# A change to a kernel

A Trainium2 kernel in Tile for eight cores. Each change is traced through the code before it is run; then its result is given, and at the end why.

## The inputs

From the reference program:

~~~python
kernel_name = 'mk_perceiver_d1_seqx_r8_101271'
~~~

The reference program's inputs, by name, type and shape, before any split over the cores:

~~~text
x: bfloat16 [2, 128, 256]
ctx_2048: bfloat16 [2, 2048, 256]
L0_xattn_Wq: bfloat16 [256, 256]
L0_xattn_Wk: bfloat16 [256, 256]
L0_xattn_Wv: bfloat16 [256, 256]
L0_attn_W_qkv: bfloat16 [256, 768]
L0_attn_b_qkv: bfloat16 [768]
L0_attn_W_out: bfloat16 [256, 256]
L0_attn_b_out: bfloat16 [256]
L0_ffn_gate_w: bfloat16 [64, 256]
L0_ffn_w_gate_up: bfloat16 [64, 352, 256]
L0_ffn_w_down: bfloat16 [64, 256, 176]
L0_ffn_ws_gate_up: bfloat16 [704, 256]
L0_ffn_ws_down: bfloat16 [256, 352]
~~~

## The kernel

This version passes the check below.

~~~python
import math
import concourse.bass as bass
from concourse import mybir
from concourse.bass import MemoryType
from concourse.masks import make_identity
from contextlib import ExitStack
BF = mybir.dt.bfloat16
F32 = mybir.dt.float32
ACT = mybir.ActivationFunctionType
ALU = mybir.AluOpType
AX = mybir.AxisListType
ET = mybir.EngineType
HG = ("core_b", "hbm")
ALL8 = ("core_a", "core_b", "hbm")
def input_shard_spec():
    return {
        "x": ("core_a", None, None),
        "ctx_2048": ("core_a", None, None),
        "L0_xattn_Wk": (HG, None),
        "L0_xattn_Wv": (HG, None),
        "L0_attn_W_qkv": (None, HG),
        "L0_attn_b_qkv": (HG,),
        "L0_ffn_w_gate_up": (ALL8, None, None),
        "L0_ffn_w_down": (ALL8, None, None),
        "L0_ffn_ws_down": (None, ALL8),
    }
def bc(ap, axis, n):
    ap = ap.unsqueeze(axis)
    shape = list(ap.shape)
    shape[axis] = n
    return ap.to_broadcast(shape)
def kernel(tc, ins, outs):
    with ExitStack() as es:
        _kernel(tc, ins, outs, es)
def _kernel(tc, ins, outs, es):
    nc = tc.nc
    full = lambda h: h[tuple(slice(None) for _ in h.shape)]
    ins = {n: full(h) for n, h in ins.items()}
    out = full(outs[0])
    x_d, ctx_d = ins["x"], ins["ctx_2048"]
    groups = [list(range(8))]
    cst = es.enter_context(tc.tile_pool(name="cst", bufs=1))
    wrk = es.enter_context(tc.tile_pool(name="wrk", bufs=2))
    region = tc.manual_schedule(engines={ET.PE, ET.Activation, ET.DVE, ET.SP, ET.Pool})
    region.__enter__()
    xs = cst.tile([128, 256], BF, name="xs")
    wkv = cst.tile([128, 2, 128], BF, name="wkv")
    wq = cst.tile([128, 2, 256], BF, name="wq")
    ctxT = cst.tile([128, 2, 2048], BF, name="ctxT")
    starts, chunks = [0, 2, 4, 8, 12], [2, 2, 4, 4, 4]
    def load_ctx(t, n):
        r = slice(t * 128, (t + n) * 128)
        nc.sync.dma_start_transpose(out=ctxT[:, :, r], in_=ctx_d[0, r, :])
    nc.scalar.dma_start(out=wq[:], in_=ins["L0_xattn_Wq"].rearrange("(o p) d -> p o d", p=128))
    nc.scalar.dma_start(out=wkv[:, 1, :], in_=ins["L0_xattn_Wv"].rearrange("r (h d) -> (r h) d", h=2))
    nc.scalar.preload_act_table_set("natural_log_exp_and_others")
    nc.sync.dma_start(out=xs[:], in_=x_d[0])
    nc.sync.dma_start(out=wkv[:, 0, :], in_=ins["L0_xattn_Wk"].rearrange("r (h d) -> (r h) d", h=2))
    load_ctx(0, 4)
    load_ctx(4, 4)
    load_ctx(8, 8)
    ps = es.enter_context(tc.tile_pool(name="ps", bufs=1, space=MemoryType.PSUM))
    cnt = [0, 0, 0]
    def bk(b, shape, dt=F32):
        cnt[0] += 1
        return ps.tile(shape, dt, name=f"b{b}_{cnt[0]}", offset=2048 * b, bufs=1)
    def ps_s():
        cnt[1] += 1
        return bk(2 * ((cnt[1] + 1) % 2), [128, 2, 512])
    def ps_tr(shape, dt=BF):
        cnt[2] += 1
        return bk(4 + cnt[2] % 2, shape, dt)
    def ps_pj(shape):
        return bk(6, shape)
    ones = cst.tile([128, 128], BF, name="ones")
    nc.vector.memset(ones[:], 1.0)
    eps5 = cst.tile([128, 1], F32, name="eps5")
    nc.vector.memset(eps5[:], 1e-5)
    eps6 = cst.tile([128, 1], F32, name="eps6")
    nc.vector.memset(eps6[:], 1e-6)
    qh = cst.tile([128, 544], BF, name="qh")
    nc.vector.memset(qh[:], 0.0)
    pid = nc.vector.partition_id()
    grp = pid % 4
    bat = pid // 4
    idf = cst.tile([128, 128], F32, name="idf")
    make_identity(nc, idf[:])
    idb = cst.tile([128, 128], BF, name="idb")
    nc.vector.tensor_copy(idb[:], idf[:])
    acc = bk(7, [128, 2, 128])
    def warm(n):
        for _ in range(n):
            nc.tensor.matmul(
                acc[:, 0, :], lhsT=ones[:], rhs=ones[:], start=True, stop=True, skip_group_check=True
            )
    warm(22)
    wgu_d = ins["L0_ffn_w_gate_up"]
    guT = cst.tile([128, 2, 2, 1408], BF, name="guT")
    wd = cst.tile([128, 2, 8, 176], BF, name="wd")
    wqkv = cst.tile([128, 2, 192], BF, name="wqkv")
    wout = cst.tile([64, 4, 256], BF, name="wout")
    bout = cst.tile([128, 256], BF, name="bout")
    bqkv = cst.tile([128, 192], BF, name="bqkv")
    gw = cst.tile([64, 256], BF, name="gw")
    sgu = cst.tile([44, 2, 256], BF, name="sgu")
    sd = cst.tile([128, 2, 44], BF, name="sd")
    nc.sync.dma_start(out=wqkv[:], in_=ins["L0_attn_W_qkv"].rearrange("(k p) n -> p k n", p=128))
    dr = es.enter_context(tc.tile_pool(name="dr", bufs=1, space=MemoryType.DRAM))
    gud = dr.tile([2, 8, 176, 256], BF, name="gud")
    for s in range(2):
        nc.sync.dma_start(out=gud[s], in_=wgu_d[:, s * 176 : (s + 1) * 176, :])
    nc.sync.dma_start(out=wout[:], in_=ins["L0_attn_W_out"].rearrange("(g p) n -> p g n", p=64))
    nc.sync.dma_start(out=bqkv[:], in_=ins["L0_attn_b_qkv"].partition_broadcast(128))
    nc.sync.dma_start(out=bout[:], in_=ins["L0_attn_b_out"].partition_broadcast(128))
    nc.sync.dma_start(out=gw[:], in_=ins["L0_ffn_gate_w"])
    for hh in range(2):
        nc.sync.dma_start(
            out=wd[:, hh], in_=ins["L0_ffn_w_down"][:, hh * 128 : (hh + 1) * 128, :].rearrange("e p f -> p e f")
        )
    wsg = ins["L0_ffn_ws_gate_up"].rearrange("(s f) d -> f s d", s=2)
    nc.sync.dma_start(out=sgu[:], in_=wsg[bass.ds(nc.sync.partition_id() * 44, 44), :, :])
    nc.sync.dma_start(out=sd[:], in_=ins["L0_ffn_ws_down"].rearrange("(k p) f -> p k f", p=128))
    for s in range(2):
        nc.sync.dma_start_transpose(out=guT[:, :, s], in_=gud[s].rearrange("e f d -> (e f) d"))
    guv = guT[:].rearrange("p k s (e j i) -> p k s i (e j)", e=8, j=16)
    vaug = cst.tile([128, 16, 8, 32], BF, name="vaug")
    for v in range(4):
        nc.gpsimd.memset(vaug[:, 4 * v : 4 * v + 4, :, 8:9], 1.0)
    qz = cst.tile([128, 4, 512], BF, name="qz")
    nc.gpsimd.memset(qz[:], 0.0)
    vs = cst.tile([128, 4, 17], BF, name="vs")
    mpad = cst.tile([128, 4, 32], BF, name="mpad")
    qk = cst.tile([128, 2, 4, 32], BF, name="qk")
    wc = cst.tile([128, 2, 192], BF, name="wc")
    st1 = wrk.tile([128, 6], F32, name="st1")
    mv1 = wrk.tile([128, 2], F32, name="mv1")
    nc.vector.bn_stats(st1[:], xs[:])
    nc.vector.bn_aggr(mv1[:], st1[:])
    xc = wrk.tile([128, 256], BF, name="xc")
    nc.vector.tensor_scalar(xc[:], xs[:], mv1[:, 0:1], None, op0=ALU.subtract)
    epsq = wrk.tile([128, 1], F32, name="epsq")
    def cp(eng, o, i):
        nc.vector.tensor_copy(o, i) if eng == "v" else nc.scalar.copy(o, i)
    kT = cst.tile([128, 8, 128], BF, name="kT")
    U = [dict() for _ in range(5)]
    def stepB(u, pk, t0=0, t1=9):
        for t in range(t0, min(t1, chunks[u])):
            c = (starts[u] + t) * 128
            for k in range(2):
                nc.tensor.matmul(
                    pk[:, t, :], lhsT=ctxT[:, k, c : c + 128], rhs=wkvT[:, k, :], start=(k == 0), stop=(k == 1)
                )
        U[u]["pk"] = pk
    def kview(t, n, s):
        return t.rearrange("p n (h d s) -> p (n h) d s", h=8, s=2)[:, :, :, s]
    def stepB2(u):
        n = chunks[u]
        kv = wrk.tile([128, 4, 128], BF, name="kv")
        nc.vector.tensor_copy(kv[:, 0:n], U[u]["pk"][:, 0:n])
        U[u]["kv"] = kv
    def stepC(u):
        s, n = starts[u], chunks[u]
        kv = U[u]["kv"][:, 0:n]
        ksq = wrk.tile([128, 32, 8], F32, name="ksq")
        nc.gpsimd.tensor_tensor(ksq[:, 0 : 8 * n], kview(kv, n, 0), kview(kv, n, 0), op=ALU.mult)
        nc.gpsimd.tensor_copy(vaug[:, s : s + n, :, 0:8].rearrange("p n h d -> p (n h) d"), kview(kv, n, 1))
        U[u]["ksq"] = ksq
    def stepD(u):
        n = chunks[u]
        ssk = wrk.tile([128, 32], F32, name="ssk", bufs=5)
        nc.vector.tensor_reduce(ssk[:, 0 : 8 * n], U[u]["ksq"][:, 0 : 8 * n], axis=AX.X, op=ALU.add)
        U[u]["ssk"] = ssk
    def stepE(u):
        m = 8 * chunks[u]
        lnk = wrk.tile([128, 32], F32, name="lnk")
        nc.scalar.activation(lnk[:, 0:m], U[u]["ssk"][:, 0:m], ACT.Ln, bias=eps6[:], scale=0.125)
        rk = wrk.tile([128, 32], F32, name="rk", bufs=5)
        nc.scalar.activation(rk[:, 0:m], lnk[:, 0:m], ACT.Exp, scale=-0.5)
        U[u]["rk"] = rk
    def stepF(u, src):
        m = 8 * chunks[u]
        kh = wrk.tile([128, 32, 8], BF, name="kh", bufs=5)
        nc.vector.tensor_tensor(kh[:, 0:m], src, bc(U[u]["rk"][:, 0:m], 2, 8), op=ALU.mult)
        U[u]["kh"] = kh
    def stepG(u):
        s, n = starts[u], chunks[u]
        pkt = bk(4 if u == 1 else 5, [128, n // 2, 128], BF)
        khf = U[u]["kh"][:].rearrange("p a d -> p (a d)")
        for t in range(n // 2):
            nc.tensor.transpose(pkt[:, t, :], khf[:, t * 128 : (t + 1) * 128], idb[:])
        nc.vector.tensor_copy(kT[:, s // 2 : (s + n) // 2, :], pkt[:])
    def lnk(u):
        m = 8 * chunks[u]
        U[u]["lnk"] = wrk.tile([128, 32], F32, name="lnk")
        nc.scalar.activation(U[u]["lnk"][:, 0:m], U[u]["ssk"][:, 0:m], ACT.Ln, bias=eps6[:], scale=0.125)
    def rk(u):
        m = 8 * chunks[u]
        U[u]["rk"] = wrk.tile([128, 32], F32, name="rk", bufs=5)
        nc.scalar.activation(U[u]["rk"][:, 0:m], U[u]["lnk"][:, 0:m], ACT.Exp, scale=-0.5)
    wqT = cst.tile([128, 2, 2, 32], BF, name="wqT")
    pwq = bk(0, [128, 4, 128], BF)
    for k in range(2):
        for o in range(2):
            nc.tensor.transpose(pwq[:, 2 * k + o, :], wq[:, o, k * 128 : (k + 1) * 128], idb[:])
    p = bk(4, [128, 2, 128], BF)
    for v in range(2):
        nc.tensor.transpose(p[:, v, :], wkv[:, v, :], idb[:])
    pxc = bk(1, [128, 2, 128], BF)
    for k in range(2):
        nc.tensor.transpose(pxc[:, k, :], xc[:, k * 128 : (k + 1) * 128], idb[:])
    warm(4)
    nc.vector.tensor_copy(wqT[:].rearrange("p k o c -> p (k o) c"), pwq[:, :, bass.ds(grp * 32, 32)])
    nc.vector.tensor_scalar(epsq[:], mv1[:, 1:2], 1e-5, 1e-6, op0=ALU.add, op1=ALU.mult)
    xcT = cst.tile([128, 2, 128], BF, name="xcT")
    nc.vector.tensor_copy(xcT[:], pxc[:])
    wkvT = cst.tile([128, 2, 128], BF, name="wkvT")
    nc.scalar.copy(wkvT[:].rearrange("p k (v r) -> p v r k", v=2), p[:].rearrange("p v (r k) -> p v r k", k=2))
    pq = bk(1, [128, 64])
    for k in range(2):
        nc.tensor.matmul(
            pq[:], lhsT=xcT[:, k, :], rhs=wqT[:, k].rearrange("p o c -> p (o c)"), start=(k == 0), stop=(k == 1)
        )
    sq = wrk.tile([128, 64], F32, name="sq")
    nc.scalar.activation(sq[:], pq[:], ACT.Square)
    ssq = wrk.tile([128, 8], F32, name="ssq")
    nc.vector.tensor_reduce(ssq[:], sq[:].rearrange("p (h d) -> p h d", d=8), axis=AX.X, op=ALU.add)
    lnq = wrk.tile([128, 8], F32, name="lnq")
    nc.scalar.activation(lnq[:], ssq[:], ACT.Ln, bias=epsq[:], scale=0.125)
    rq = wrk.tile([128, 8], F32, name="rq")
    pk0 = bk(2, [128, 2, 128])
    stepB(0, pk0)
    pk1 = bk(6, [128, 2, 128])
    stepB(1, pk1)
    def ksqa(u, pk):
        ksq_ = wrk.tile([128, 32, 8], F32, name="ksq")
        nc.scalar.activation(ksq_[:, 0:16], kview(pk[:], 2, 0), ACT.Square)
        U[u]["ksq"] = ksq_
    ksqa(0, pk0)
    nc.scalar.activation(rq[:], lnq[:], ACT.Exp, scale=-0.5)
    ksqa(1, pk1)
    stepD(0)
    pk2 = bk(5, [128, 4, 128])
    stepB(2, pk2)
    lnk(0)
    for c in range(2):
        nc.vector.tensor_tensor(
            qh[:].rearrange("p (h x) -> p h x", x=136)[:, :, 64 * c : 64 * c + 64].rearrange(
                "p h (o y) -> p o h y", o=2
            )[:, :, :, 0:8],
            pq[:].rearrange("p (o h d) -> p o h d", o=2, d=8),
            bc(rq[:].rearrange("p (o h) -> p o h", o=2), 3, 8), op=ALU.mult,
        )
    pqT = [bk(0, [128, 2, 128], BF), bk(3, [128, 2, 128], BF)]
    for c in range(4):
        nc.tensor.transpose(pqT[c // 2][:, c % 2, :], qh[:, 128 * c : 128 * c + 128], idb[:])
    stepD(1)
    rk(0)
    lnk(1)
    qbd = cst.tile([128, 4, 128], BF, name="qbd")
    qbdf = qbd[:].rearrange("p h q -> p (h q)")
    stepF(0, kview(pk0[:], 2, 0))
    nc.scalar.copy(qbd[:, 2:4], pqT[1][:])
    nc.vector.tensor_copy(qbd[:, 0:2], pqT[0][:])
    rk(1)
    pkt0 = bk(1, [128, 128], BF)
    nc.tensor.transpose(pkt0[:], U[0]["kh"][:].rearrange("p a d -> p (a d)")[:, 0:128], idb[:])
    nc.vector.tensor_copy(kT[:, 0, :], pkt0[:])
    nc.scalar.copy(vaug[:, 0:2, :, 0:8].rearrange("p n h d -> p (n h) d"), kview(pk0[:], 2, 1))
    nc.scalar.copy(vaug[:, 2:4, :, 0:8].rearrange("p n h d -> p (n h) d"), kview(pk1[:], 2, 1))
    warm(4)
    stepF(1, kview(pk1[:], 2, 0))
    sps, pts = {}, {}
    def S(t):
        sp = ps_s()
        for j in range(2):
            r = 64 * (t % 2) + 32 * j
            if t < 4:
                nc.tensor.matmul(
                    sp[:, j, :], lhsT=kT[r : r + 32, t // 2, :], rhs=qbdf[r : r + 32, :], start=True, stop=True,
                    tile_position=(r, 0),
                )
            else:
                nc.tensor.matmul(sp[:, j, :], lhsT=kT[:, t // 2, :], rhs=qz[:, r // 32, :], start=True, stop=True)
        sps[t] = sp
    def E(t):
        pt = wrk.tile([128, 2, 4, 128], BF, name="p", bufs=4)
        nc.scalar.activation(pt[:].rearrange("p j h q -> p j (h q)"), sps[t][:], ACT.Exp, scale=float(8 ** -0.5))
        pts[t] = pt
    pv = acc[:, 0, 0:72].rearrange("p (j h d) -> p j h d", j=2, h=4)
    def PV(t):
        for j in range(2):
            for h in range(4):
                nc.tensor.matmul(
                    pv[:, j, h, :], lhsT=pts[t][:, j, h, :], rhs=vaug[:, t, 4 * j + h, 0:9],
                    start=(t == 0 and j == 0 and h == 0), stop=(t == 15), skip_group_check=True,
                )
    wdf = wd[:].rearrange("p h e f -> p h (e f)")
    wdT = cst.tile([128, 12, 256], BF, name="wdT")
    sguT = cst.tile([128, 2, 2, 128], BF, name="sguT")
    gwT = cst.tile([128, 2, 64], BF, name="gwT")
    def trS(p):
        psg = p[:, 0:176].rearrange("p (s k f) -> p s k f", s=2, k=2)
        for s in range(2):
            for k in range(2):
                nc.tensor.transpose(psg[:, s, k, :], sgu[:, s, k * 128 : (k + 1) * 128], idb[0:44, 0:44])
        psd = p[0:44, 256:512].rearrange("p (k h) -> p k h", k=2)
        for k in range(2):
            nc.tensor.transpose(psd[:, k, :], sd[:, k, :], idb[:])
        pgw = p[:, 512:640].rearrange("p (k e) -> p k e", k=2)
        for k in range(2):
            nc.tensor.transpose(pgw[:, k, :], gw[:, k * 128 : (k + 1) * 128], idb[0:64, 0:64])
        nc.scalar.copy(sguT[:, :, :, 0:44], psg)
        nc.scalar.copy(wdT[0:44, 11, :].rearrange("p (k h) -> p k h", k=2), psd)
        nc.scalar.copy(gwT[:], pgw)
    x1 = cst.tile([128, 8, 64], BF, name="x1")
    def stepBh(u, h):
        if h == 0:
            U[u]["pk"] = bk({3: 4, 4: 6}[u], [128, 4, 128])
        stepB(u, U[u]["pk"], 2 * h, 2 * h + 2)
    def stepV(u, eng):
        s, n = starts[u], chunks[u]
        eng.tensor_copy(
            vaug[:, s : s + n, :, 0:8].rearrange("p n h d -> p (n h) d"), kview(U[u]["kv"][:, 0:n], n, 1)
        )
    def stepC2(u):
        n = chunks[u]
        ksq = wrk.tile([128, 32, 8], BF, name="ksqb")
        k_ = kview(U[u]["kv"][:, 0:n], n, 0)
        nc.vector.tensor_tensor(ksq[:, 0 : 8 * n], k_, k_, op=ALU.mult)
        U[u]["ksq"] = ksq
        stepV(u, nc.gpsimd)
    S(0)
    S(1)
    stepG(1)
    for v in range(4):
        nc.gpsimd.tensor_copy(qz[32 * v : 32 * v + 32, v, :], qbdf[32 * v : 32 * v + 32, :])
    region.__exit__(None, None, None)
    nc.gpsimd.memset(sguT[:], 0.0)
    nc.gpsimd.memset(wdT[:, 11, :], 0.0)
    es.enter_context(tc.manual_schedule(engines={ET.PE, ET.Activation, ET.DVE, ET.SP}))
    def ksqr(u):
        ksq = wrk.tile([128, 32, 8], BF, name="ksqb")
        U[u]["kk"] = kk = wrk.tile([128, 32, 8], BF, name="kk")
        nc.vector.tensor_copy(kk[:], kview(U[u]["pk"][:], 4, 0))
        nc.vector.tensor_tensor(ksq[:], kk[:], kk[:], op=ALU.mult)
        U[u]["ksq"] = ksq
        stepD(u)
    def vcopy(u):
        s = starts[u]
        nc.vector.tensor_copy(
            vaug[:, s : s + 4, :, 0:8].rearrange("p n h d -> p (n h) d"), kview(U[u]["pk"][:], 4, 1)
        )
    def sq2():
        ksqr(2)
    ksq4 = lambda: ksqr(4)
    v4 = lambda: vcopy(4)
    def slotF(u):
        stepF(u, kview(U[u]["kv"][:], 4, 0))
    def kvsq(u):
        stepB2(u)
        stepC2(u)
        stepD(u)
    def warm6(n):
        w6 = bk(6, [128, 128])
        for _ in range(n):
            nc.tensor.matmul(w6[:], lhsT=ones[:], rhs=ones[:], start=True, stop=True)
    I32 = mybir.dt.int32
    def newton(u, eng):
        m = 8 * chunks[u]
        a = wrk.tile([128, 32], F32, name="nwa")
        eng.tensor_scalar(a[:, 0:m], U[u]["ssk"][:, 0:m], 0.125, 1e-6, op0=ALU.mult, op1=ALU.add)
        y = wrk.tile([128, 32], F32, name="rk", bufs=5)
        eng.tensor_scalar(
            y[:, 0:m].bitcast(I32), a[:, 0:m].bitcast(I32), -0.5, float(0x5F3759DF), op0=ALU.mult, op1=ALU.add
        )
        yield
        t = wrk.tile([128, 32], F32, name="nwt")
        for _ in range(2):
            eng.tensor_tensor(t[:, 0:m], y[:, 0:m], y[:, 0:m], op=ALU.mult)
            yield
            if eng is nc.vector:
                eng.scalar_tensor_tensor(t[:, 0:m], t[:, 0:m], -0.5, a[:, 0:m], op0=ALU.mult, op1=ALU.mult)
                yield
                eng.scalar_tensor_tensor(y[:, 0:m], t[:, 0:m], 1.5, y[:, 0:m], op0=ALU.add, op1=ALU.mult)
            else:
                eng.tensor_tensor(t[:, 0:m], t[:, 0:m], a[:, 0:m], op=ALU.mult)
                eng.tensor_scalar(t[:, 0:m], t[:, 0:m], -0.5, 1.5, op0=ALU.mult, op1=ALU.add)
                eng.tensor_tensor(y[:, 0:m], t[:, 0:m], y[:, 0:m], op=ALU.mult)
            yield
        U[u]["rk"] = y
    def run(g):
        for _ in g:
            pass
    pre = {}
    mid = {
        0: lambda: (stepBh(3, 0), stepBh(3, 1)),
        1: lambda: (stepF(2, U[2]["kk"][:]), stepG(2)),
    }
    post = {
        0: lambda: (ksqr(2), run(newton(2, nc.vector)), vcopy(2)),
        1: lambda: (ksqr(3), run(newton(3, nc.vector)), vcopy(3)),
        2: lambda: (stepBh(4, 0), stepBh(4, 1)),
        3: lambda: (ksqr(4), run(newton(4, nc.gpsimd)), vcopy(4)),
        5: lambda: (stepF(3, U[3]["kk"][:]), stepG(3)),
        8: lambda: (stepF(4, U[4]["kk"][:]), stepG(4)),
        12: lambda: (center(), consts()),
    }
    def norm_check():
        z = wrk.tile([128, 136], F32, name="z")
        c = 0
        for s_, r_, m in [(U[u]["ssk"], U[u]["rk"], 8 * chunks[u]) for u in range(5)] + [(ssq, rq, 8)]:
            nc.gpsimd.tensor_tensor(z[:, c : c + m], s_[:, 0:m], r_[:, 0:m], op=ALU.mult)
            nc.gpsimd.tensor_tensor(z[:, c : c + m], z[:, c : c + m], r_[:, 0:m], op=ALU.mult)
            c += m
        nc.gpsimd.tensor_scalar(z[:], z[:], 16.0, None, op0=ALU.is_gt)
        nc.gpsimd.tensor_tensor(z[:, 0:8], z[:, 0:8], z[:, 128:136], op=ALU.add)
        for m in (64, 32, 16, 8, 4, 2, 1):
            nc.gpsimd.tensor_tensor(z[:, 0:m], z[:, 0:m], z[:, m : 2 * m], op=ALU.add)
        zm = wrk.tile([1, 1], F32, name="zm")
        nc.gpsimd.tensor_reduce(zm[:], z[:, 0:1], axis=AX.C, op=ALU.add)
        bad = wrk.tile([1, 1], mybir.dt.int32, name="bad")
        nc.gpsimd.tensor_scalar(bad[:], zm[:, 0:1], 0.0, None, op0=ALU.is_gt)
        return nc.values_load(bad[:], engines=[ET.Pool], min_val=0, max_val=1)
    xown = cst.tile([128, 2, 32], BF, name="xown")
    selx = cst.tile([128, 16], BF, name="selx")
    def center():
        pw = bk(6, [128, 192])
        for k in range(2):
            nc.tensor.matmul(pw[:], lhsT=ones[:], rhs=wp[:, k].rearrange("p s c -> p (s c)"), start=(k == 0), stop=(k == 1))
        nc.vector.scalar_tensor_tensor(
            wc[:], bc(pw[:], 1, 2), -1.0 / 256, wp[:].rearrange("p k s c -> p k (s c)"), op0=ALU.mult, op1=ALU.add
        )
    def consts():
        for s in range(3):
            nc.vector.tensor_copy(
                bq[:, s].rearrange("p (h d) -> p h d", h=4),
                bqkv[:].rearrange("p (h c) -> p h c", h=4)[:, :, 16 * s : 16 * s + 16],
            )
        nc.vector.tensor_copy(selx[:], idb[:, bass.ds(pid * 16, 16)])
        nc.vector.tensor_copy(xown[:], xs[:].rearrange("p (j c) -> p j c", j=2)[:, :, bass.ds(grp * 32, 32)])
        with nc.allow_low_precision(reason="0/1 mask"):
            nc.vector.tensor_reduce(selr[:], idf[:].rearrange("p (r a) -> p a r", r=8), axis=AX.X, op=ALU.add)
    wp = cst.tile([128, 2, 3, 64], BF, name="wp")
    bq = cst.tile([128, 3, 64], BF, name="bq")
    selr = cst.tile([128, 16], BF, name="selr")
    for t in range(16):
        E(t)
        if t in pre:
            pre[t]()
        if t + 2 < 16:
            S(t + 2)
        if t in mid:
            mid[t]()
        PV(t)
        if t in post:
            post[t]()
        if t == 10:
            cc1_ctx = tc.collective(replica_groups=groups, shared_outs=[x1[:]], sems=1)
            cc1 = cc1_ctx.__enter__()
            for s in range(3):
                for k in range(2):
                    nc.gpsimd.tensor_copy(
                        wp[:, k, s].rearrange("p (h d) -> p h d", h=4),
                        wqkv[:, k].rearrange("p (h c) -> p h c", h=4)[:, :, 16 * s : 16 * s + 16],
                    )
            unsafe = norm_check()
            nc.gpsimd.memset(vs[:], 1.0)
            nc.gpsimd.memset(mpad[:], 0.0)
            nc.gpsimd.memset(qk[:], 0.0)
    def max_attention():
        g = nc.gpsimd
        qd = dr.tile([64, 128], BF, name="qd")
        md = dr.tile([8, 16, 128], F32, name="md")
        me = dr.tile([8, 128], F32, name="me")
        nd = dr.tile([8, 9, 128], F32, name="nd")
        for o in range(2):
            for h in range(4):
                r = 32 * o + 8 * h
                g.dma_start(out=qd[r : r + 8, :], in_=qbd[r : r + 8, h, :])
        qB = cst.tile([128, 64, 128], BF, name="qB")
        g.dma_start(out=qB[:].rearrange("p c q -> p (c q)"), in_=qd[:].flatten().partition_broadcast(128))
        kall = cst.tile([128, 16, 8, 8], BF, name="kall")
        for u in range(5):
            s, n = starts[u], chunks[u]
            g.tensor_copy(kall[:, s : s + n], U[u]["kh"][:, 0 : 8 * n].rearrange("p (t h) d -> p t h d", h=8))
        base = cst.tile([128, 1], F32, name="base")
        g.memset(base[:], math.exp(8 ** -0.5))
        pr = cst.tile([128, 5, 16, 128], F32, name="pr")
        m1 = cst.tile([1, 128], F32, name="m1")
        mb = cst.tile([128, 128], F32, name="mb")
        n1 = cst.tile([1, 9, 128], F32, name="n1")
        sc, m16 = pr[:, 4], pr[0:16, 0]
        for h in range(8):
            for e in range(2):
                g.tensor_tensor(
                    pr[:, 0:4], bc(kall[:, :, h, 4 * e : 4 * e + 4].rearrange("p t d -> p d t"), 3, 128),
                    bc(qB[:, 8 * h + 4 * e : 8 * h + 4 * e + 4, :], 2, 16), op=ALU.mult,
                )
                g.tensor_tensor(pr[:, 0:2], pr[:, 0:2], pr[:, 2:4], op=ALU.add)
                if e:
                    g.tensor_tensor(sc, sc, pr[:, 0], op=ALU.add)
                    g.tensor_tensor(sc, sc, pr[:, 1], op=ALU.add)
                else:
                    g.tensor_tensor(sc, pr[:, 0], pr[:, 1], op=ALU.add)
            g.tensor_reduce(m16[0:1], sc, axis=AX.C, op=ALU.max)
            g.dma_start(out=md[h : h + 1], in_=m16[0:1])
            g.dma_start(out=m16[:, 0, :], in_=md[h])
            g.tensor_reduce(m1[:], m16[:, 0, :], axis=AX.C, op=ALU.max)
            g.dma_start(out=me[h : h + 1, :], in_=m1[:])
            g.dma_start(out=mb[:], in_=me[h, :].partition_broadcast(128))
            g.tensor_tensor(sc, sc, bc(mb[:], 1, 16), op=ALU.subtract)
            scf = sc.rearrange("p t q -> p (t q)")
            g.tensor_tensor(scf, base[:].to_broadcast([128, 2048]), scf, op=ALU.pow)
            for e in range(2):
                g.tensor_tensor(
                    pr[:, 0:4], bc(vaug[:, :, h, 4 * e : 4 * e + 4].rearrange("p t d -> p d t"), 3, 128),
                    bc(sc, 1, 4), op=ALU.mult,
                )
                w = 4 + e
                for n in (8, 4, 2, 1):
                    g.tensor_tensor(pr[:, 0:w, 0:n], pr[:, 0:w, 0:n], pr[:, 0:w, n : 2 * n], op=ALU.add)
                g.tensor_reduce(n1[:, 4 * e : 4 * e + w], pr[:, 0:w, 0], axis=AX.C, op=ALU.add)
            g.dma_start(out=nd[h : h + 1], in_=n1[:])
        num = cst.tile([128, 8, 9], F32, name="num")
        g.dma_start(out=num[:], in_=nd[:].rearrange("h d q -> q h d"))
        neg = cst.tile([128, 1], F32, name="neg")
        g.memset(neg[:], -1.0)
        g.tensor_tensor(num[:, :, 8], num[:, :, 8], neg[:].to_broadcast([128, 8]), op=ALU.pow)
        g.tensor_tensor(num[:, :, 0:8], num[:, :, 0:8], bc(num[:, :, 8], 2, 8), op=ALU.mult)
        g.tensor_tensor(
            mine[:].rearrange("p j (h d) -> p j h d", d=8), num[:, :, 0:8].rearrange("p (j h) d -> p j h d", j=2),
            xown[:].rearrange("p j (h d) -> p j h d", d=8), op=ALU.add,
        )
    def warmb(b, n):
        t = bk(b, [128, 128])
        for _ in range(n):
            nc.tensor.matmul(t[:], lhsT=ones[:], rhs=ones[:], start=True, stop=True)
    rden = wrk.tile([128, 2, 4], F32, name="rden")
    nc.vector.reciprocal(rden[:], pv[:, :, :, 8])
    o1 = wrk.tile([128, 2, 4, 8], F32, name="o1")
    nc.vector.tensor_tensor(
        o1[:].rearrange("p j h d -> p (j h) d"), pv[:, :, :, 0:8].rearrange("p j h d -> p (j h) d"),
        bc(rden[:].rearrange("p j h -> p (j h)"), 2, 8), op=ALU.mult,
    )
    mine = wrk.tile([128, 2, 32], BF, name="mine")
    nc.vector.tensor_tensor(
        mine[:], o1[:].rearrange("p j h d -> p j (h d)"),
        xown[:], op=ALU.add,
    )
    with tc.If(unsafe != 0):
        max_attention()
    (recv,) = cc1.sems
    inc = cc1.remote_dma_broadcast_einops(
        x1[:], mine[:].rearrange("p j c -> p (j c)"), remote_sem=recv, repeat="R p f -> S p R f"
    )
    cc1.wait_inc(recv, inc, acquire=[x1[:]])
    cc1_ctx.__exit__(None, None, None)
    banks = [4, 5, 6, 0, 1, 2, 3, 4, 5]
    def trans(blk, n, bank, eng):
        p = bk(bank, [128, n, 2, 128], BF)
        for a in range(n):
            for k in range(2):
                nc.tensor.transpose(p[:, a, k, :], blk(a, k), idb[:])
        return p
    def late_wd(i0, n, bank, eng):
        p = trans(lambda a, k: wdf[:, k, i0 + a :: 11], n, bank, eng)
        cp(eng, wdT[:, i0 : i0 + n, :].rearrange("p i (k h) -> p i k h", k=2), p[:])
    late_wd(0, 2, 4, "s")
    late_wd(2, 3, 5, "v")
    warmb(7, 10)
    warmb(7, 5)
    at = cst.tile([64, 8, 128], BF, name="at")
    cc2_ctx = tc.collective(replica_groups=groups, shared_outs=[at[:]], sems=1)
    cc2 = cc2_ctx.__enter__()
    def rstd_of(var, name):
        ln = wrk.tile([128, 1], F32, name="ln_" + name)
        nc.scalar.activation(ln[:], var, ACT.Ln, bias=eps5[:])
        r = wrk.tile([128, 1], F32, name="r_" + name)
        nc.scalar.activation(r[:], ln[:], ACT.Exp, scale=-0.5)
        return r
    x1o = x1[:, bass.ds(bat * 4, 4), :]
    x1c = wrk.tile([128, 256], BF, name="x1c")
    nc.vector.tensor_copy(
        x1c[:].rearrange("p (j g c) -> p g j c", j=2, g=4), x1o.rearrange("p g (j c) -> p g j c", j=2)
    )
    p = bk(6, [128, 2, 128], BF)
    for k in range(2):
        nc.tensor.transpose(p[:, k, :], x1c[:, k * 128 : (k + 1) * 128], idb[:])
    st2 = wrk.tile([128, 6], F32, name="st2")
    nc.vector.bn_stats(st2[:], x1c[:])
    mv2 = wrk.tile([128, 2], F32, name="mv2")
    x1T = wrk.tile([128, 2, 128], BF, name="x1T")
    nc.vector.tensor_copy(x1T[:], p[:])
    nc.vector.bn_aggr(mv2[:], st2[:])
    r2 = rstd_of(mv2[:, 1:2], "2")
    warmb(7, 5)
    pp = bk(4, [128, 192])
    for k in range(2):
        nc.tensor.matmul(pp[:], lhsT=x1T[:, k, :], rhs=wc[:, k, :], start=(k == 0), stop=(k == 1))
    nc.vector.scalar_tensor_tensor(
        qk[:].rearrange("p s h c -> p (s h) c")[:, :, 0:16], pp[:, 0:128].rearrange("p (h d) -> p h d", d=16), r2[:],
        bq[:, 0:2].rearrange("p s (h d) -> p (s h) d", d=16), op0=ALU.mult, op1=ALU.add,
    )
    warmb(7, 12)
    qkT = wrk.tile([128, 2, 128], BF, name="qkT")
    for s in range(2):
        pt_ = bk(5 + s, [128, 128], BF)
        nc.tensor.transpose(pt_[:], qk[:, s].rearrange("p h c -> p (h c)"), idb[:])
        cp("vs"[s], qkT[:, s, :], pt_[:])
    warmb(7, 7)
    qsT, ksT = qkT[:, 0, :], qkT[:, 1, :]
    nc.vector.scalar_tensor_tensor(
        vs[:, :, 0:16], pp[:, 128:192].rearrange("p (h d) -> p h d", d=16), r2[:],
        bq[:, 2].rearrange("p (h d) -> p h d", d=16), op0=ALU.mult, op1=ALU.add,
    )
    sq_, ss = [], []
    for hp in range(2):
        s = bk(2 * hp, [128, 2, 512])
        sq_.append(s)
        for u in range(2):
            r = 32 * (2 * hp + u)
            nc.tensor.matmul(s[:, u, 0:128], lhsT=qsT[r : r + 16, :], rhs=ksT[r : r + 16, :], start=True, stop=True, tile_position=(r, 0))
    for hp in range(2):
        nc.vector.tensor_reduce(mpad[:, 2 * hp : 2 * hp + 2, 0:1], sq_[hp][:, :, 0:128], axis=AX.X, op=ALU.max, negate=True)
    for hp in range(2):
        s = bk(4 + 2 * hp, [128, 2, 512])
        ss.append(s)
        for u in range(2):
            r = 32 * (2 * hp + u)
            nc.tensor.matmul(s[:, u, 0:128], lhsT=ksT[r : r + 16, :], rhs=qsT[r : r + 16, :], start=True, stop=False, tile_position=(r, 0))
    mTs = []
    for hp in range(2):
        pm = bk(hp, [64, 128], BF)
        nc.tensor.transpose(pm[:], mpad[:, 2 * hp : 2 * hp + 2].rearrange("p h c -> p (h c)"), idb[:])
        mT = wrk.tile([64, 128], BF, name=f"mT{hp}")
        cp("sv"[hp], mT[:], pm[:])
        mTs.append(mT)
    px = [bk(2, [128, 256]), bk(3, [128, 256])]
    def px_init(b):
        nc.tensor.matmul(
            px[b][:], lhsT=idb[:], rhs=x1[:, 4 * b : 4 * b + 4, :].rearrange("p g (j c) -> p j g c", j=2),
            start=True, stop=False,
        )
        nc.tensor.matmul(px[b][:], lhsT=idb[:], rhs=bout[:], start=False, stop=False)
    pt = wrk.tile([128, 4, 128], BF, name="pt")
    for hp in range(2):
        for u in range(2):
            nc.tensor.matmul(
                ss[hp][:, u, 0:128], lhsT=ones[32 * u : 32 * u + 1, :], rhs=mTs[hp][32 * u : 32 * u + 1, :],
                start=False, stop=True, tile_position=(32 * u, 0),
            )
        nc.scalar.activation(pt[:, 2 * hp : 2 * hp + 2, :], ss[hp][:, :, 0:128], ACT.Exp, scale=0.25)
    px_init(0)
    pa = bk(0, [128, 4, 17])
    for h in range(4):
        nc.tensor.matmul(pa[:, h, :], lhsT=pt[:, h, :], rhs=vs[:, h, :], start=True, stop=True)
    px_init(1)
    rs = wrk.tile([128, 4], F32, name="rs")
    nc.vector.reciprocal(rs[:], pa[:, :, 16])
    ao = wrk.tile([128, 4, 16], BF, name="ao")
    nc.vector.tensor_tensor(ao[:], pa[:, :, 0:16], bc(rs[:], 2, 16), op=ALU.mult)
    pao = bk(6, [64, 128], BF)
    nc.tensor.transpose(pao[:], ao[:].rearrange("p h d -> p (h d)"), idb[:])
    mine2 = wrk.tile([64, 128], BF, name="mine2")
    nc.vector.tensor_copy(mine2[:], pao[:])
    (recv,) = cc2.sems
    inc = cc2.remote_dma_broadcast_einops(at[:], mine2[:], remote_sem=recv, repeat="R p f -> S p R f")
    cc2.wait_inc(recv, inc, acquire=[at[:]])
    cc2_ctx.__exit__(None, None, None)
    late_wd(5, 3, 5, "s")
    late_wd(8, 3, 6, "v")
    trS(bk(7, [128, 1024], BF))
    rv = cst.tile([128, 512], BF, name="rv")
    cc3_ctx = tc.collective(replica_groups=groups, shared_outs=[rv[:]], sems=1)
    cc3 = cc3_ctx.__enter__()
    for b in range(2):
        for g in range(4):
            nc.tensor.matmul(px[b][:], lhsT=at[:, 4 * b + g, :], rhs=wout[:, g, :], start=False, stop=(g == 3))
    xT = cst.tile([128, 2, 256], BF, name="xT")
    mv3 = cst.tile([128, 2, 2], F32, name="mv3")
    xn3 = cst.tile([128, 2, 256], BF, name="xn3")
    r3 = []
    for b in range(2):
        st3 = wrk.tile([128, 6], F32, name="st3")
        nc.vector.bn_stats(st3[:], px[b][:])
        nc.vector.bn_aggr(mv3[:, b, :], st3[:])
        r3.append(rstd_of(mv3[:, b, 1:2], "3"))
    nc.scalar.preload_act_table_set("silu_and_others")
    for b in range(2):
        nc.vector.tensor_scalar(
            xn3[:, b, :], px[b][:], mv3[:, b, 0:1], r3[b][:], op0=ALU.subtract, op1=ALU.mult
        )
    x2 = cst.tile([128, 2, 256], F32, name="x2")
    for b in range(2):
        nc.scalar.copy(x2[:, b, :], px[b][:])
    pl = [bk(0, [128, 64]), bk(1, [128, 64])]
    warmb(1, 18)
    for b in range(2):
        pxt = bk(6 + b, [128, 2, 128], BF)
        for k in range(2):
            nc.tensor.transpose(pxt[:, k, :], xn3[:, b, k * 128 : (k + 1) * 128], idb[:])
        nc.vector.tensor_copy(xT[:, :, b * 128 : (b + 1) * 128], pxt[:])
        if b == 0:
            warmb(1, 3)
    def PL(b):
        for k in range(2):
            nc.tensor.matmul(
                pl[b][:], lhsT=xT[:, k, b * 128 : (b + 1) * 128], rhs=gwT[:, k, :], start=(k == 0), stop=(k == 1)
            )
    top = wrk.tile([128, 2, 8], F32, name="top")
    ntop = wrk.tile([128, 2], F32, name="ntop")
    th = wrk.tile([128, 2, 64], F32, name="th")
    ex = wrk.tile([128, 2, 64], F32, name="ex")
    s64 = wrk.tile([128, 2], F32, name="s64")
    s6 = wrk.tile([128, 2], F32, name="s6")
    w = wrk.tile([128, 2, 64], F32, name="w")
    hall = cst.tile([128, 12, 256], BF, name="hall")
    gus, sgs = {}, {}
    pairs = [[11, 0], [1, 2], [3, 4], [5, 6], [7, 8], [9, 10]]
    def GU(n, bs=slice(0, 256), gs=(0, 1)):
        if n not in gus:
            gus[n] = bk([4, 6, 2][n % 3], [128, 2, 2, 256])
        for g in gs:
            for a, i in enumerate(pairs[n]):
                for k in range(2):
                    lhsT = guv[:, k, g, i] if i < 11 else sguT[:, g, k, :]
                    nc.tensor.matmul(gus[n][:, g, a, bs], lhsT=lhsT, rhs=xT[:, k, bs], start=(k == 0), stop=(k == 1))
    def SI(n):
        sgs[n] = wrk.tile([128, 2, 256], BF, name="sg", bufs=3)
        nc.scalar.activation(sgs[n][:], gus[n][:, 0], ACT.Silu)
    us = {}
    def CU(n):
        us[n] = wrk.tile([128, 2, 256], BF, name="u", bufs=3)
        nc.scalar.copy(us[n][:], gus[n][:, 1])
    def HU(n):
        i = pairs[n][0]
        if n:
            nc.vector.tensor_tensor(hall[:, i : i + 2, :], sgs[n][:], us[n][:], op=ALU.mult)
        else:
            for a, i in enumerate(pairs[0]):
                nc.vector.tensor_tensor(hall[:, i, :], sgs[0][:, a], us[0][:, a], op=ALU.mult)
    def HC(n):
        i, q = (pairs[n][0], 2) if n else (0, 1)
        nc.vector.tensor_tensor(hall[:, i : i + q, :], hall[:, i : i + q, :], bc(comb[:], 1, q), op=ALU.mult)
    PL(0)
    GU(0, slice(0, 128), (0,))
    PL(1)
    GU(0, slice(0, 128), (1,))
    GU(0, slice(128, 256))
    for b in range(2):
        nc.vector.max(top[:, b, :], pl[b][:])
    nc.vector.tensor_scalar(ntop[:], top[:, :, 0], -0.5, None, op0=ALU.mult)
    for b in range(2):
        nc.scalar.activation(th[:, b, :], pl[b][:], ACT.Tanh, bias=ntop[:, b : b + 1], scale=0.5)
    ys_ = []
    def DN(n):
        for i, b in [(i, b) for i in pairs[n] for b in range(2)] if n < 5 else [(i, b) for b in range(2) for i in pairs[n]]:
                nc.tensor.matmul(
                    ys_[b][:], lhsT=hall[:, i, b * 128 : (b + 1) * 128], rhs=wdT[:, i, :],
                    start=(i == 11), stop=(i == 10),
                )
    nth = wrk.tile([128, 2, 64], F32, name="nth")
    nc.vector.tensor_scalar(nth[:], th[:], -1.0, 1.0, op0=ALU.mult, op1=ALU.add)
    nc.vector.reciprocal(nth[:], nth[:])
    for b in range(2):
        nc.vector.scalar_tensor_tensor(
            ex[:, b, :], th[:, b, :], 1.0, nth[:, b, :], op0=ALU.add, op1=ALU.mult, accum_out=s64[:, b : b + 1]
        )
    for b in range(2):
        nc.vector.scalar_tensor_tensor(
            w[:, b, :], pl[b][:], top[:, b, 5:6], ex[:, b, :], op0=ALU.is_ge, op1=ALU.mult, accum_out=s6[:, b : b + 1]
        )
    den = wrk.tile([128, 2], F32, name="den")
    nc.vector.scalar_tensor_tensor(den[:], s64[:], 1e-20, s6[:], op0=ALU.mult, op1=ALU.add)
    rd = wrk.tile([128, 2], F32, name="rd")
    nc.vector.reciprocal(rd[:], den[:])
    cmb = wrk.tile([128, 2, 8, 16], BF, name="cmb")
    for b in range(2):
        nc.vector.tensor_scalar(
            cmb[:, b], bc(w[:, b, bass.ds(pid * 8, 8)], 2, 16), rd[:, b : b + 1], None, op0=ALU.mult
        )
    comb = cst.tile([128, 256], BF, name="comb")
    for n in range(4):
        if n:
            GU(n)
        SI(n)
        CU(n)
    pc = bk(1, [128, 2, 128], BF)
    for b in range(2):
        nc.tensor.transpose(pc[:, b, :], cmb[:, b].rearrange("p e j -> p (e j)"), idb[:])
    HU(0)
    nc.vector.tensor_copy(comb[:], pc[:].rearrange("p b t -> p (b t)"))
    HC(0)
    for n in range(4, 6):
        GU(n)
        SI(n)
        CU(n)
    for n in range(1, 6):
        HU(n)
        HC(n)
    ys_ += [bk(0, [128, 256]), bk(1, [128, 256])]
    for n in range(6):
        DN(n)
    ys = wrk.tile([128, 2, 256], BF, name="ys")
    nc.vector.tensor_copy(ys[:, 0], ys_[0][:])
    nc.scalar.copy(ys[:, 1], ys_[1][:])
    (recv,) = cc3.sems
    inc = cc3.remote_dma_broadcast_einops(
        rv[:], ys[:].rearrange("p b h -> p (b h)"), remote_sem=recv, rearrange="R (S a) c -> S (R a) c", sizes={"a": 16}
    )
    x2s = cst.tile([128, 2, 2, 256], BF, name="x2s")
    nc.gpsimd.tensor_copy(x2s[:, 0], x2[:])
    nc.gpsimd.tensor_tensor(x2s[:, 1], x2[:], x2s[:, 0], op=ALU.subtract)
    cc3.wait_inc(recv, inc, acquire=[rv[:]])
    cc3_ctx.__exit__(None, None, None)
    fin = cst.tile([128, 512], BF, name="fin")
    cc4_ctx = tc.collective(replica_groups=groups, shared_outs=[fin[:]], sems=1)
    cc4 = cc4_ctx.__enter__()
    pr = [bk(4, [16, 256]), bk(5, [16, 256])]
    for b in range(2):
        for v in range(2):
            nc.tensor.matmul(pr[b][:], lhsT=selx[:], rhs=x2s[:, v, b, :], start=(v == 0), stop=False)
    warmb(2, 8)
    rsum = wrk.tile([16, 512], BF, name="rsum")
    for b in range(2):
        nc.tensor.matmul(pr[b][:], lhsT=selr[:], rhs=rv[:, 256 * b : 256 * b + 256], start=False, stop=True)
        cp("vs"[b], rsum[:, 256 * b : 256 * b + 256], pr[b][:])
    (recv,) = cc4.sems
    inc = cc4.remote_dma_broadcast_einops(fin[:], rsum[:], remote_sem=recv, repeat="R a c -> S (R a) c")
    cc4.wait_inc(recv, inc, acquire=[fin[:]])
    cc4_ctx.__exit__(None, None, None)
    nc.sync.dma_start(out=out.rearrange("b p h -> p b h"), in_=fin[:].rearrange("p (b h) -> p b h", b=2))
~~~

## The check

Each version is built for the chip and then run in the instruction-level simulator with its race detector on. The run must end, and the outputs must be finite and agree with the reference within bounds. A version can fail by a data race, a semaphore race, a deadlock, NaN or inf, wrong values, a read of memory that it has not written, or a refusal by the build. The simulator fills memory that was never written with NaN and refuses most reads of bytes that still belong to an earlier tile. Tile gives a tile its slot at its first write; tiles of one tag take their slots in the order in which the code first writes them, while other ready work may be reordered; a deadlock over slots is found when the kernel is built. The race detector takes semaphore waits and drains, with what follows from them, as order. Queue order serves between TensorE's matmuls and transposes, except in the row-tile case below; on another engine it does not order a compute instruction's write after an earlier compute instruction's read, whatever the distance. It also counts as data races, when nothing orders them, two engines on one PSUM bank and 32-partition quadrant, reads included; two matmuls from different row tiles of one tiling mode into one bank and quadrant; and two Pool instructions in which different Q7 cores both read or both write the same 16 partitions, the cores being counted from each operand's start partition. A wait on an engine's compute instruction covers its earlier compute instructions. Most reads of SBUF or PSUM bytes last written under another tensor's name are refused, padding included.

## Change 1, to the kernel above

~~~diff
--- before.py
+++ after.py
@@ -106,9 +106,8 @@
     sd = cst.tile([128, 2, 44], BF, name="sd")
     nc.sync.dma_start(out=wqkv[:], in_=ins["L0_attn_W_qkv"].rearrange("(k p) n -> p k n", p=128))
     dr = es.enter_context(tc.tile_pool(name="dr", bufs=1, space=MemoryType.DRAM))
-    gud = dr.tile([2, 8, 176, 256], BF, name="gud")
-    for s in range(2):
-        nc.sync.dma_start(out=gud[s], in_=wgu_d[:, s * 176 : (s + 1) * 176, :])
+    gun = cst.tile([128, 2, 2816], BF, name="gun")
+    nc.sync.dma_start_transpose(out=gun[:], in_=wgu_d.rearrange("e f d -> (e f) d"))
     nc.sync.dma_start(out=wout[:], in_=ins["L0_attn_W_out"].rearrange("(g p) n -> p g n", p=64))
     nc.sync.dma_start(out=bqkv[:], in_=ins["L0_attn_b_qkv"].partition_broadcast(128))
     nc.sync.dma_start(out=bout[:], in_=ins["L0_attn_b_out"].partition_broadcast(128))
@@ -120,8 +119,6 @@
     wsg = ins["L0_ffn_ws_gate_up"].rearrange("(s f) d -> f s d", s=2)
     nc.sync.dma_start(out=sgu[:], in_=wsg[bass.ds(nc.sync.partition_id() * 44, 44), :, :])
     nc.sync.dma_start(out=sd[:], in_=ins["L0_ffn_ws_down"].rearrange("(k p) f -> p k f", p=128))
-    for s in range(2):
-        nc.sync.dma_start_transpose(out=guT[:, :, s], in_=gud[s].rearrange("e f d -> (e f) d"))
     guv = guT[:].rearrange("p k s (e j i) -> p k s i (e j)", e=8, j=16)
     vaug = cst.tile([128, 16, 8, 32], BF, name="vaug")
     for v in range(4):
@@ -184,7 +181,7 @@
         U[u]["kh"] = kh
     def stepG(u):
         s, n = starts[u], chunks[u]
-        pkt = bk(4 if u == 1 else 5, [128, n // 2, 128], BF)
+        pkt = bk({1: 4, 2: 6, 3: 5, 4: 5}[u], [128, n // 2, 128], BF)
         khf = U[u]["kh"][:].rearrange("p a d -> p (a d)")
         for t in range(n // 2):
             nc.tensor.transpose(pkt[:, t, :], khf[:, t * 128 : (t + 1) * 128], idb[:])
@@ -202,12 +199,12 @@
     for k in range(2):
         for o in range(2):
             nc.tensor.transpose(pwq[:, 2 * k + o, :], wq[:, o, k * 128 : (k + 1) * 128], idb[:])
+    pxc = bk(1, [128, 2, 128], BF)
+    for k in range(2):
+        nc.tensor.transpose(pxc[:, k, :], xc[:, k * 128 : (k + 1) * 128], idb[:])
     p = bk(4, [128, 2, 128], BF)
     for v in range(2):
         nc.tensor.transpose(p[:, v, :], wkv[:, v, :], idb[:])
-    pxc = bk(1, [128, 2, 128], BF)
-    for k in range(2):
-        nc.tensor.transpose(pxc[:, k, :], xc[:, k * 128 : (k + 1) * 128], idb[:])
     warm(4)
     nc.vector.tensor_copy(wqT[:].rearrange("p k o c -> p (k o) c"), pwq[:, :, bass.ds(grp * 32, 32)])
     nc.vector.tensor_scalar(epsq[:], mv1[:, 1:2], 1e-5, 1e-6, op0=ALU.add, op1=ALU.mult)
@@ -265,16 +262,24 @@
     pkt0 = bk(1, [128, 128], BF)
     nc.tensor.transpose(pkt0[:], U[0]["kh"][:].rearrange("p a d -> p (a d)")[:, 0:128], idb[:])
     nc.vector.tensor_copy(kT[:, 0, :], pkt0[:])
+    def kcopy(u):
+        U[u]["kk"] = kk = wrk.tile([128, 32, 8], BF, name="kk")
+        nc.vector.tensor_copy(kk[:], kview(U[u]["pk"][:], 4, 0))
+    def ksqr(u):
+        U[u]["ksq"] = ksq = wrk.tile([128, 32, 8], BF, name="ksqb")
+        nc.vector.tensor_tensor(ksq[:], U[u]["kk"][:], U[u]["kk"][:], op=ALU.mult)
+    kcopy(2)
     nc.scalar.copy(vaug[:, 0:2, :, 0:8].rearrange("p n h d -> p (n h) d"), kview(pk0[:], 2, 1))
     nc.scalar.copy(vaug[:, 2:4, :, 0:8].rearrange("p n h d -> p (n h) d"), kview(pk1[:], 2, 1))
     warm(4)
     stepF(1, kview(pk1[:], 2, 0))
+    ksqr(2)
     sps, pts = {}, {}
     def S(t):
         sp = ps_s()
         for j in range(2):
             r = 64 * (t % 2) + 32 * j
-            if t < 4:
+            if t < 2:
                 nc.tensor.matmul(
                     sp[:, j, :], lhsT=kT[r : r + 32, t // 2, :], rhs=qbdf[r : r + 32, :], start=True, stop=True,
                     tile_position=(r, 0),
@@ -332,38 +337,18 @@
     S(0)
     S(1)
     stepG(1)
+    stepD(2)
     for v in range(4):
         nc.gpsimd.tensor_copy(qz[32 * v : 32 * v + 32, v, :], qbdf[32 * v : 32 * v + 32, :])
     region.__exit__(None, None, None)
     nc.gpsimd.memset(sguT[:], 0.0)
     nc.gpsimd.memset(wdT[:, 11, :], 0.0)
     es.enter_context(tc.manual_schedule(engines={ET.PE, ET.Activation, ET.DVE, ET.SP}))
-    def ksqr(u):
-        ksq = wrk.tile([128, 32, 8], BF, name="ksqb")
-        U[u]["kk"] = kk = wrk.tile([128, 32, 8], BF, name="kk")
-        nc.vector.tensor_copy(kk[:], kview(U[u]["pk"][:], 4, 0))
-        nc.vector.tensor_tensor(ksq[:], kk[:], kk[:], op=ALU.mult)
-        U[u]["ksq"] = ksq
-        stepD(u)
     def vcopy(u):
         s = starts[u]
         nc.vector.tensor_copy(
             vaug[:, s : s + 4, :, 0:8].rearrange("p n h d -> p (n h) d"), kview(U[u]["pk"][:], 4, 1)
         )
-    def sq2():
-        ksqr(2)
-    ksq4 = lambda: ksqr(4)
-    v4 = lambda: vcopy(4)
-    def slotF(u):
-        stepF(u, kview(U[u]["kv"][:], 4, 0))
-    def kvsq(u):
-        stepB2(u)
-        stepC2(u)
-        stepD(u)
-    def warm6(n):
-        w6 = bk(6, [128, 128])
-        for _ in range(n):
-            nc.tensor.matmul(w6[:], lhsT=ones[:], rhs=ones[:], start=True, stop=True)
     I32 = mybir.dt.int32
     def newton(u, eng):
         m = 8 * chunks[u]
@@ -391,19 +376,35 @@
     def run(g):
         for _ in g:
             pass
-    pre = {}
+    def newton_v(u, v=None):
+        for n, _ in enumerate(newton(u, nc.vector)):
+            if n == 2 and v is not None:
+                vcopy(v)
+    def compact(k, s):
+        nc.vector.tensor_copy(
+            guT[:, k, s].rearrange("p (e f) -> p e f", e=8),
+            gun[:, k].rearrange("p (e s f) -> p s e f", e=8, s=2)[:, s],
+        )
+    pre = {
+        6: lambda: (stepF(3, U[3]["kk"][:]), stepG(3)),
+        10: lambda: stepG(4),
+    }
     mid = {
         0: lambda: (stepBh(3, 0), stepBh(3, 1)),
-        1: lambda: (stepF(2, U[2]["kk"][:]), stepG(2)),
+        1: lambda: (stepF(2, U[2]["kk"][:]), kcopy(3), stepG(2)),
     }
     post = {
-        0: lambda: (ksqr(2), run(newton(2, nc.vector)), vcopy(2)),
-        1: lambda: (ksqr(3), run(newton(3, nc.vector)), vcopy(3)),
-        2: lambda: (stepBh(4, 0), stepBh(4, 1)),
-        3: lambda: (ksqr(4), run(newton(4, nc.gpsimd)), vcopy(4)),
-        5: lambda: (stepF(3, U[3]["kk"][:]), stepG(3)),
-        8: lambda: (stepF(4, U[4]["kk"][:]), stepG(4)),
+        0: lambda: newton_v(2),
+        1: lambda: (ksqr(3), stepD(3), newton_v(3, 2)),
+        3: lambda: (stepBh(4, 0), stepBh(4, 1)),
+        6: lambda: (kcopy(4), ksqr(4), stepD(4), vcopy(3)),
+        7: lambda: newton_v(4),
+        9: lambda: (stepF(4, U[4]["kk"][:]), compact(0, 0)),
+        10: lambda: vcopy(4),
+        11: lambda: compact(0, 1),
         12: lambda: (center(), consts()),
+        13: lambda: compact(1, 0),
+        14: lambda: compact(1, 1),
     }
     def norm_check():
         z = wrk.tile([128, 136], F32, name="z")
~~~

### Trace

1. Inventory, in diff order.
 - `gud` (DRAM) and its two copies go. `gun` [128, 2, 2816] BF enters `cst`, filled by one `dma_start_transpose` on SP.
 - The two late transposes into `guT` go.
 - `stepG` banks become {1:4, 2:6, 3:5, 4:5}.
 - The `pxc` transposes (bank 1) move before `p` (bank 4).
 - `kcopy`/`ksqr` are defined early; `kcopy(2)` and `ksqr(2)` run before `S(0)` (tags `kk`, `ksqb`).
 - `S` uses row tiles only for t < 2, so S(2) and S(3) read `qz`.
 - `stepD(2)` moves before the region exit. Unused helpers are dropped.
 - `newton_v` and `compact` are added, and `pre`/`mid`/`post` are rearranged; u=4 Newton moves from Pool to DVE.

2. Does the single transpose give the right layout? The old slices `s * 176 : (s + 1) * 176` show local rows of 352 = 2·176 for 8 experts, so "(e f) d" is 2816 × 256. Output is 2 column halves of 128 by 2816, the form of `ctxT[:, :, r]` from `ctx_d[0, r, :]`. The destination is SBUF, the elements are 2-byte, 2816 = 16·176, and the issuer is SP, one of the two (SP or ACT) to which the Trainium skill's DMA page limits a plain transpose. Every transpose is issued from SP, hence one stream; its two-stream corruption does not arise. The source is an input, so no earlier DMA must be awaited.

3. Who writes `guT` now? `compact(k, s)` writes `guT[:, k, s]` as (e f), 8·176 = 1408, from `gun[:, k]` split "(e s f)", 8·2·176 = 2816, index s. Column e·352 + s·176 + f goes to e·176 + f, the old order. Calls are (0,0) after t=9, (0,1) after 11, (1,0) after 13 and (1,1) after 14: all four quarters. First reads are in `GU`, after cc2. The DVE waits for the `gun` DMA; SP's transposes wait on no DVE work, so no cycle forms here.

4. Space. `gun` adds 2·2816·2 = 11264 B per partition. Adding up `cst` including `max_attention` (`pr` 40960, `qB` 16384, `guT` 11264, `ctxT` 8192, `vaug` 8192 and the rest) gives about 145 KB before, 156.4 KB after. `wrk` sums to about 44.1 KB (`p` 4·2048, `sg` and `u` 3·1024 each, and so on). Total is near 200.5 KB against about 208 KiB, leaving roughly 12 KB. It fits.

5. Is bank 5 reused too early, since `vcopy(2)` is now later? `pk2` (bank 5) is read by `kcopy(2)` and, inside `newton_v(3, 2)`, by `vcopy(2)` after t=1. `stepG(2)` at mid[1] precedes that, but now takes bank 6. The next bank 5 tile is `stepG(3)` at pre[6], after `vcopy(2)`, then `stepG(4)` at pre[10]. The changed dictionary in `stepG` removes the overlap.

6. Bank 6 sequence: `pk1` is last read by `stepF(1, kview(pk1[:], 2, 0))` and the ACT copy before S(0). `pkt` of u=2 is written and copied at mid[1]. `pk4` is first written at post[3], last read by `vcopy(4)` at post[10]; `center()` at post[12] takes it next. Bank 4: `p`, then u=1's `pkt`, then `pk3` from mid[0], last read by `vcopy(3)` at post[6]; `late_wd` follows after the loop. No old tile is read after its successor starts.

7. Does the moved `pxc` block alter a dependency? It reads `xc`, made earlier by the DVE from `xs`; `p` reads `wkv`. Neither feeds the other, and bank 1's next tile `pq` still follows `xcT`'s copy. PE only waits in another order.

8. S(2) and S(3) with `qz`: S(2) is emitted at t=0, after the four Pool copies `qz[32 * v : 32 * v + 32, v, :]`. For t=2, r = 0 and 32 pick v = 0, 1; for t=3, v = 2, 3. `qz` is zero outside the v block, so the full-height product with `kT[:, 1, :]` equals the former 32-row product. All 128 rows of `kT[:, 1]` come from `stepG(1)`, emitted before. The remaining row tiles, S(0) and S(1), put each j in its own bank: 0/1 and 2/3. S(2) takes banks 0-1 only after E(0) has read S(0)'s tile.

9. K chain by hand.
 - u=2: `kcopy`, `ksqr`, `stepD` before the loop; Newton at post[0] sets `rk`; `stepF(2)`, `stepG(2)` at mid[1]; S(4) is emitted at t=2. In time.
 - u=3: `pk3` at mid[0], `kcopy(3)` at mid[1], `ksqr`, `stepD`, Newton at post[1], F and G at pre[6]; S(8) follows `pre` in the same trip.
 - u=4: matmuls at post[3], square at post[6], Newton at post[7], `stepF` at post[9], `stepG` at pre[10]; S(12) follows.

10. V chain: `vcopy(2)` at post[1] precedes PV(4); `vcopy(3)` at post[6] precedes PV(8); `vcopy(4)` at post[10] precedes PV(12). In `newton_v`, the generator yields seven times (one plus three per pass), so n == 2 is reached and `vcopy(2)` really runs. The generator is exhausted, so `U[u]["rk"] = y` executes.

11. Tags. `kk` has two slots and three tiles: u=4's write at post[6] needs u=2's release, whose last reader is `stepF(2)` at mid[1]. u=3's reader is pre[6]. `ksqb` third write likewise follows `stepD(2)`. `ssk`, `rk`, `kh` have five slots for five tiles, needed by `norm_check` and `max_attention`; at t=10 u=4's `ssk` (post[6]) and `rk` (post[7]) exist. No slot cycle.

12. Same-engine neighbours on the DVE: `kcopy` then `ksqr`, and the chained Newton steps, are read-after-write pairs, where the skill's Vector page warns that the drain gives no safety. All go through named tiles whose overlaps Tile tracks and guards with semaphores; the bitcast views of `y` and `a` are unchanged. `compact` has one SBUF input starting at partition 0, so no quadrant hazard. The u=4 Newton uses the DVE branch already used for u=2 and 3.

13. Dropped names: `sq2`, `ksq4`, `v4`, `slotF`, `kvsq`, `warm6` have no remaining caller; `run` is left unused but defined.

14. Weighing: no fault follows from the printed lines. The riskiest new access is `vcopy(2)` reading bank 5 after `stepG(2)`, closed by `{1: 4, 2: 6, 3: 5, 4: 5}[u]`. A residual doubt is an unseen builder limit on the 2816-row transpose. The forecast is a pass.

Verdict before the run: it passes the check (chance of passing: 86 in 100).

### Result

The version passed the check.

## Why change 1 passed

A near version deadlocked:

~~~text
concourse.bass_interp.DeadlockException: Deadlock detected!
Tile b5_18_367 (needed by I-368, InstMatmult from kernel.py::187) is waiting for a slot of tag 'offset=10240 bytes=2048 bufs=1 align_bytes=32' of pool 'ps' (bufs=1); all of that tag's slots are held by b5_8_249.
If the tiles on a line above must be live at the same time, raise bufs= for their tag or give some of them another tag.
If tiles on the same bytes must be live at the same time, give one of them other bytes, for example with offset= or a larger ring window.
Core 0, ins I-369, InstMatmult from kernel.py::187 deadlocked waiting for instruction I-368, InstMatmult from kernel.py::187 to start in instruction I-369
[cut]
~~~

From that version to this one:

~~~diff
--- before.py
+++ after.py
@@ -182,5 +182,5 @@
     def stepG(u):
         s, n = starts[u], chunks[u]
-        pkt = bk(4 if u == 1 else 5, [128, n // 2, 128], BF)
+        pkt = bk({1: 4, 2: 6, 3: 5, 4: 5}[u], [128, n // 2, 128], BF)
         khf = U[u]["kh"][:].rearrange("p a d -> p (a d)")
         for t in range(n // 2):
~~~

The easiest place to break was bank 5. `pk2` sits there from `stepB(2, pk2)`, and the change postpones its last reader: `vcopy(2)` now runs inside `newton_v(3, 2)` at post[1], after `stepG(2)` at mid[1].

In the near version `stepG` still chose `4 if u == 1 else 5`, so u=2's transposes asked for bank 5. The message fits: the tag is `offset=10240`, which is 2048·5; the waiter `b5_18_367` is first written by a TensorE instruction; the holder is `b5_8_249`, which is `pk2`: `bk` puts the bank and its call count into the name, the eighth call makes `pk2`, and the eighteenth makes the `pkt` of `stepG(2)`. The holder is released only after `vcopy(2)`. That copy stands behind the `kT` copy of `stepG(2)` in the DVE's fixed order, and that copy needs the waiting transposes: a cycle.

The dictionary gives u=2 bank 6, where `pk1` has finished being read before the loop. Bank 5 is next wanted by `stepG(3)` at pre[6], long after `vcopy(2)`.

The rule is from the message and code: with `bufs=1` at one offset, a new tile waits for every access of the old one, and the manual schedule keeps the written order.

In the kernel before the change, `vcopy(2)` was in post[0], ahead of `stepG(2)` in mid[1], so bank 5 sufficed.

The trace in hindsight. Step 5 decided it: it found `vcopy(2)` after `stepG(2)` and named the dictionary as what removes the overlap. It put the danger as reuse "too early"; the near run shows it appears as a build deadlock.

The seven yields of step 10 recount correctly: one plus three in each of two passes, so n == 2 is reached.

Step 4's totals are rounded and only some of their terms are printed, but a recount of the tiles gives the same figures; the build's acceptance settles that the kernel fits. The pass also settles the doubt in step 14 about the 2816-row transpose for the builder and simulator; on a chip it is not run. Step 2's layout rests on the old slices, and the agreeing values settle it.

To carry over. When a change postpones the last read of a tile in a one-slot PSUM bank, check whether the next tile at that offset is written earlier in a fixed schedule, and whether the late read sits on an engine queue behind work that needs the new tile.
